# A change to a kernel

A Trainium2 kernel in raw Bass. Each change is traced through the code before it is run; then its result is given, and at the end why.

## The inputs

The reference program's inputs, by name, type and shape:

~~~text
x: float32 [256, 512]
src: int32 [4096]
dst: int32 [4096]
edge_weight: float32 [4096]
L0_gnn_weight: float32 [512, 512]
L0_gnn_bias: float32 [512]
L0_mix_Wq: float32 [512, 512]
L0_mix_bq: float32 [512]
L0_mix_Wk: float32 [512, 512]
L0_mix_bk: float32 [512]
L0_mix_Wv: float32 [512, 512]
L0_mix_bv: float32 [512]
L0_mix_Wp: float32 [512, 512]
L0_mix_bp: float32 [512]
L0_ffn_r_w1: float32 [512, 128]
L0_ffn_r_b1: float32 [128]
L0_ffn_r_w2: float32 [128, 3]
L0_ffn_r_b2: float32 [3]
L0_ffn_wq0: float32 [512, 512]
L0_ffn_wk0: float32 [512, 512]
L0_ffn_wv0: float32 [512, 512]
L0_ffn_wo0: float32 [512, 512]
L0_ffn_wq1: float32 [512, 512]
L0_ffn_wk1: float32 [512, 256]
L0_ffn_wv1: float32 [512, 256]
L0_ffn_wo1: float32 [512, 512]
L0_ffn_wq2: float32 [512, 512]
L0_ffn_wk2: float32 [512, 64]
L0_ffn_wv2: float32 [512, 64]
L0_ffn_wo2: float32 [512, 512]
L1_gnn_Wm: float32 [512, 256]
L1_gnn_bm: float32 [256]
L1_gnn_W1: float32 [512, 128]
L1_gnn_b1: float32 [128]
L1_gnn_gamma: float32 [128]
L1_gnn_beta: float32 [128]
L1_gnn_W2: float32 [128, 512]
L1_gnn_b2: float32 [512]
L1_mix_Wq: float32 [512, 512]
L1_mix_Wk: float32 [512, 512]
L1_mix_Wv: float32 [512, 512]
L1_mix_Wo: float32 [512, 512]
L1_mix_omega_q: float32 [64, 64]
L1_mix_omega_k: float32 [64, 64]
L1_ffn_router_w1: float32 [128, 512]
L1_ffn_router_b1: float32 [128]
L1_ffn_router_w2: float32 [8, 128]
L1_ffn_router_b2: float32 [8]
L1_ffn_norm_s_w: float32 [512]
L1_ffn_norm_s_b: float32 [512]
L1_ffn_norm_t_w: float32 [512]
L1_ffn_norm_t_b: float32 [512]
L1_ffn_sp_in_w: float32 [4, 1536, 512]
L1_ffn_sp_in_b: float32 [4, 1536]
L1_ffn_sp_out_w: float32 [4, 512, 512]
L1_ffn_sp_out_b: float32 [4, 512]
L1_ffn_tq_w: float32 [4, 512, 512]
L1_ffn_tq_b: float32 [4, 512]
L1_ffn_tk_w: float32 [4, 512, 512]
L1_ffn_tk_b: float32 [4, 512]
L1_ffn_tv_w: float32 [4, 512, 512]
L1_ffn_tv_b: float32 [4, 512]
L1_ffn_tp_w: float32 [4, 512, 512]
L1_ffn_tp_b: float32 [4, 512]
L1_ffn_cross_in_w: float32 [1536, 512]
L1_ffn_cross_in_b: float32 [1536]
L1_ffn_cross_out_w: float32 [512, 512]
L1_ffn_cross_out_b: float32 [512]
L1_ffn_norm_mlp_w: float32 [512]
L1_ffn_norm_mlp_b: float32 [512]
L1_ffn_mlp_w1: float32 [2048, 512]
L1_ffn_mlp_b1: float32 [2048]
L1_ffn_mlp_w2: float32 [512, 2048]
L1_ffn_mlp_b2: float32 [512]
~~~

## The kernel

This version passes the check below. Parts that the changes do not touch are left out, as marked.

~~~python
from contextlib import ExitStack
import numpy as np
import concourse.bass as bass
from concourse import mybir
ALU = mybir.AluOpType
ACT = mybir.ActivationFunctionType
AX = mybir.AxisListType
F32 = mybir.dt.float32
BF16 = mybir.dt.bfloat16
I32 = mybir.dt.int32
F32R = mybir.dt.float32r
P = 128
# ... lines 13 to 15 left out
NT = N // P
DC = D // P
HP = H // 2
HID = 128
E = 4096
EC = E // P
# ... lines 22 to 29 stand in the diff
SCALE = 0.125
MASKED = -1e30
RAW = 12
SPLIT = 4
ROWS = 4
WEIGHTS = (["mix_v", "mix_k", "mix_q", "gnn", "mix_p", "ffn_q", "ffn_k", "ffn_v", "ffn_o", "graph",
# ... lines 36 to 38 left out
STATIC = [w for w in WEIGHTS if w.split("_")[0] not in ("ffn", "sp", "tm")]
PART = {"q": 0, "k": 1, "v": 2, "o": 3}
BIAS_ROWS = ["mix_v", "mix_k", "gnn", "mix_p", "graph_in", "graph_out", "sp_v", "tm_v", "cr_v", "cr_o", "down"]
ROW_BEFORE = {"mix_k": ["mix_v", "mix_k"], "mix_q": ["gnn", "mix_p"], "graph": ["graph_in", "graph_out"],
# ... lines 43 to 54 left out
def meanwhile(a, p):
    jobs = MEANWHILE.get(a, [])
# ... lines 57 to 64 left out
JOBS = (["gateT"] + both("xT0", "mix_v", "mix_k", "mix_q", "gnn") + both("mix.kv") + ["mix.den"]
# ... lines 66 to 81 left out
ROW_DONE = {"mix_k": "mix_k.1", "mix_v": "mix_v.1", "gnn": "mix_p.1", "mix_p": "mix_p.1", "graph_in": "g.hid",
            "graph_out": "g.out.1", "sp_v": "sp_v.1", "tm_v": "tm_v.1", "cr_v": "cr_v.1", "cr_o": "cr_o.1",
            "down": "down.1"}
FIRST_CONSTS, IOTA_CONST, ALL_CONSTS = 3, 4, 16
LOW_ON_VECTOR = [4 * WEIGHTS.index(w) + c for w, cs in (("mix_v", (1, 3)), ("mix_q", (1, 3)), ("ffn_q", (1, 3)),
                                                        ("ffn_k", (1, 3)), ("per_o", (1,)), ("sp_q", (1, 3)),
                                                        ("sp_k", (1, 3))) for c in cs]
LOW_ON_POOL = [k for k in range(4 * len(WEIGHTS)) if k not in LOW_ON_VECTOR]
HIGH = both("xT0", "mix.oT", "xT1", "ffn.oT", "xT2", "g.msg", "per.oT", "sp.oT", "tm.oT", "cr.oT")
LN_IN0, LN_FFN, LN_IN1, LN_GRAPH, LN_X3, LN_Z, LN_MLP = range(7)
def build(nc, x, edges, gate, cols, rows, router_rows, routers, omegas, weights, ffn_w, sp_w, tm_w,
          sp_cols, tm_cols, sp_row, tm_row, out):
    with ExitStack() as ctx:
        def sb(name, shape, dt=F32):
            return ctx.enter_context(nc.sbuf_tensor(name, shape, dt))
        def sem(name):
            return ctx.enter_context(nc.semaphore(name))
# ... lines 99 to 105 left out
        XT = [sb(f"XT{i}", [P, DC, N], F32R) for i in range(2)]
        with ExitStack() as counting:
            hot_odd = counting.enter_context(nc.sbuf_tensor("hot_odd", [P, EG, 4, N], F32R))
# ... lines 109 to 115 left out
        with ExitStack() as early:
# ... lines 117 to 121 left out
            with ExitStack() as counting:
                hot_even = counting.enter_context(nc.sbuf_tensor("hot_even", [P, EG, 4, N], F32R))
# ... lines 124 to 135 left out
        router_w = sb("router_w", [P, 2, DC * HID])
        col = sb("col", [P, NCOLS])
        scol = sb("scol", [P, 3 * DC])
        tcol = sb("tcol", [P, 3 * DC])
        rrow = sb("rrow", [1, 16])
        desc = sb("desc", [1, 4])
# ... lines 142 to 148 stand in the diff
        gmax = sb("gmax", [P, 4])
        bn = sb("bn", [P, NT, 6])
        mv = sb("mv", [P, NT, 2])
        ve = sb("ve", [P, NT])
        rstd = sb("rstd", [P, NT])
        half = sb("half", [P, NT])
# ... lines 155 to 168 left out
        hot = big[:, :].bitcast(BF16).rearrange("p (b c k n) -> p b c k n", b=2, c=EG, k=4)
        hotlo = big2[:, :].bitcast(BF16).rearrange("p (b c n) -> p b c n", b=2, c=EG)
        hot6, hot7 = [b[:, :, :].rearrange("p a n -> p (a n)").bitcast(BF16).rearrange("p (c k n) -> p c k n", c=EG, k=4)
                      for b in (PR, PT)]
        hotlo6, hotlo7 = [b[:, :, :].rearrange("p t n -> p (t n)").bitcast(BF16).rearrange("p (c n) -> p c n", c=EG)
# ... lines 174 to 186 left out
        SP, TM = XT, XT2
# ... lines 188 to 193 left out
        raw_loaded = [sem(f"raw_loaded{i}") for i in range(RAW)]
        high_done = sem("high_done")
        low_done = [sem("low_by_pool"), sem("low_by_vector")]
        high_taken = sem("high_taken")
        full_form = sem("full_form")
        split_high = sem("split_high")
        split_low = sem("split_low")
        q_high, q_low, k_high = sem("q_high"), sem("q_low"), sem("k_high")
        row_loaded = [sem(f"row_loaded{i}") for i in range(ROWS)]
        full = [sem(f"bank_full{i}") for i in range(ROTATING)]
        read = [sem(f"bank_read{i}") for i in range(ROTATING)]
        acc_full, acc_read = sem("acc_full"), sem("acc_read")
        x_loaded = [sem(f"x_loaded{t}") for t in range(NT)]
        edges_loaded, params_loaded = sem("edges_loaded"), sem("params_loaded")
# ... lines 208 to 214 stand in the diff
        ln_var, ln_rstd, ln_out = sem("ln_var"), sem("ln_rstd"), sem("ln_out")
        biases_added, graph_biased = sem("biases_added"), sem("graph_biased")
        deg_ready, dinv_ready = sem("deg_ready"), sem("dinv_ready")
        adj_ready, att_ready = sem("adj_ready"), sem("att_ready")
        phi_in, phi_exp, phi_ready = sem("phi_in"), sem("phi_exp"), sem("phi_ready")
        score_max = sem("score_max")
        logit_max, logit_exp, route_ready = sem("logit_max"), sem("logit_exp"), sem("route_ready")
        out_ready, out_stored = sem("out_ready"), sem("out_stored")
        dve_step = sem("dve_step")
# ... lines 224 to 233 left out
        def quarter(w, c):
            return 4 * WEIGHTS.index(w) + c
        def low_ready(eng, k):
            if k in LOW_ON_VECTOR:
                eng.wait_ge(low_done[1], LOW_ON_VECTOR.index(k) + 1)
            else:
                eng.wait_ge(low_done[0], LOW_ON_POOL.index(k) + 1)
# ... lines 241 to 243 left out
        def high_out(eng, job):
            eng.wait_ge(high_taken, HIGH.index(job) + 1)
        def hots(g):
            if g < DEFERRED:
                return (hot_odd if g % 2 else hot_even), None
            if g < 6:
                return hot[:, g % 2, :, :, :], hotlo[:, g % 2, :, :]
            return (hot6, hotlo6) if g == 6 else (hot7, hotlo7)
# ... lines 252 to 258 left out
        def row(name):
            return rslot[:, BIAS_ROWS.index(name) % ROWS, :]
# ... lines 261 to 264 left out
        def token(t):
            return slice(t * P, (t + 1) * P)
        block = ctx.enter_context(nc.Block())
        @block.sync
        def _(sp):
            for t in range(NT):
                sp.dma_start(X[:, t, :], x[t * P:(t + 1) * P, :]).then_inc(x_loaded[t], 16)
            index = {}
            def load_row(name):
                i = BIAS_ROWS.index(name)
                if i >= ROWS:
                    stored(sp, ROW_DONE[BIAS_ROWS[i - ROWS]])
                if name == "sp_v":
                    src = sp_row[bass.ds(index["sp"], 1), :]
                elif name == "tm_v":
                    src = tm_row[bass.ds(index["tm"], 1), :]
                else:
                    j = STATIC_ROWS.index(name)
                    src = rows[j:j + 1, :]
                sp.dma_start(row(name), src.partition_broadcast(P)).then_inc(row_loaded[i % ROWS], 16)
            def load_weight(w):
                family, part = (w.split("_") + [""])[:2]
# ... lines 287 to 298 left out
            for w in WEIGHTS:
# ... lines 300 to 317 left out
                if w == "mix_p":
                    sp.dma_start(router_w[:, :, :], routers).then_inc(params_loaded, 16)
                    sp.dma_start(rrow[:, :], router_rows).then_inc(params_loaded, 16)
                    sp.wait_ge(consts, ALL_CONSTS)
# ... lines 322 to 330 left out
        def _(pe):
# ... lines 332 to 387 left out
            def both_tiles(w, src):
                pss = [take(f"{w}.{t}") for t in range(NT)]
                for c in range(DC + LAG):
                    if c < DC:
                        pe.wait_ge(high_done, quarter(w, c) + 1)
                        for t in range(NT):
                            mm(pss[t][:, :], src[0][:, c, token(t)], parts(quarter(w, c))[0], start=c == 0, stop=False)
# ... lines 395 to 401 left out
                    for t in range(NT):
                        mm(pss[t][:, :], src[0][:, b, token(t)], low, start=False, stop=False)
                        last = mm(pss[t][:, :], src[1][:, b, token(t)], high, start=False, stop=b == DC - 1)
                        if b == DC - 1:
                            last.then_inc(full_of(f"{w}.{t}"), 1)
            def both_halves(w, src):
                pss = [take(f"{w}.{j}") for j in range(2)]
                def passes(c, w_part, x_part, begin=False):
                    for j in range(2):
                        for f in range(2):
                            last = mm(pss[j][:, f * N:(f + 1) * N],
                                      parts(quarter(w, c))[w_part][:, token(2 * j + f)], src[x_part][:, c, :],
                                      start=begin and f == 0, stop=False, skip_group_check=True)
# ... lines 415 to 448 left out
            def two_chunks(prefix, src, n):
                pss = [take(f"{prefix}.{j}") for j in range(2)]
                for t in range(NT):
                    pe.wait_ge(ln_out, 2 * n + t + 1)
                    for j in range(2):
                        for f in range(2):
                            at = f * N + t * P
                            last = transpose(pss[j][:, at:at + P], src[:, t, token(2 * j + f)], ident[:, :])
                        if t == NT - 1:
                            last.then_inc(full_of(f"{prefix}.{j}"), 1)
            def graph_w(at, n):
# ... lines 460 to 470 stand in the diff
                    for t in range(NT):
                        src = h[:, c, 0, token(t)]
                        mm(acc[t][:, :], src, h[:, c, 1:3, :], start=g == c == 0, stop=False, skip_group_check=True)
# ... lines 474 to 493 stand in the diff
                    last.then_inc(sums_full, 1)
            def linear_sums(name, kphi, first):
                pe.wait_ge(phi_ready, first + 2)
                for i in range(2):
                    ps = take(f"{name}.kv.{i}")
                    for p in range(2):
                        for t in range(NT):
                            last = mm(ps[:, p * (P + 1):(p + 1) * (P + 1)], kphi[:, t, token(2 * i + p)],
                                      V[:, t, 2 * i + p, :], start=t == 0, stop=t == NT - 1)
                    last.then_inc(full_of(f"{name}.kv.{i}"), 1)
            def linear_products(name, qphi, first):
# ... lines 505 to 510 left out
                for t in range(NT):
                    for p in range(HP):
                        at = t * H + 2 * p
                        last = mm(ps[:, at:at + 2], qphi[:, p, token(t)], KS[:, p, :], start=True, stop=True)
                last.then_inc(full_of(f"{name}.den"), 1)
                for t in range(NT):
                    ps = take(f"{name}.num.{t}")
                    for p in range(HP):
                        last = mm(ps[:, token(p)], qphi[:, p, token(t)], KV[:, p, :], start=True, stop=True)
                    last.then_inc(full_of(f"{name}.num.{t}"), 1)
            def heads_to_features(name):
                for t in range(NT):
# ... lines 523 to 525 left out
                    if name in ATTENTIONS:
                        pe.wait_ge(acc_read, 1 + 2 * ATTENTIONS.index(name) + t + 1)
                    else:
                        stored(pe, f"{name}.num.{t}")
                    for c in range(DC):
                        last = transpose(ps[:, token(c)], O[:, t, token(c)], ident[:, :])
                    last.then_inc(full_of(f"{name}.oT.{t}"), 1)
            def router_hidden(n):
# ... lines 534 to 536 left out
                for c in range(DC):
                    last = mm(ps[:, 0:1], router_w[:, n, token(c)], pool_c[:, c:c + 1], start=c == 0, stop=c == DC - 1)
# ... lines 539 to 545 left out
            def attention(name):
                a, causal = ATTENTIONS.index(name), name == "tm"
                def scores(pair):
# ... lines 549 to 559 left out
                    if not causal:
                        for t in range(NT):
                            at, last_tile = slice(t * N, (t + 1) * N), t == NT - 1
                            for q, k in ((0, 0), (0, 1), (1, 0)):
                                for i in range(2):
                                    last = mm(pss[i][:, at], halves_of(QR[q], token(t))[i],
                                              halves_of(KR[k], slice(None))[i], start=t == q == k == 0, stop=q == 1,
                                              skip_group_check=True)
# ... lines 568 to 570 left out
                    for t in range(NT):
                        for i in range(2):
                            mm(pss[i][:, t * N:t * N + (t + 1) * P], halves_of(Q, token(t))[i],
                               halves_of(K, slice(0, (t + 1) * P))[i], start=t == 0, stop=False, skip_group_check=True)
                    for i in range(2):
                        for t in range(NT):
                            last = mm(pss[i][:, t * N + t * P:t * N + (t + 1) * P], ident16[:, :], mask16[:, :],
                                      start=False, stop=True, skip_group_check=True)
                        last.then_inc(full_of(f"{name}.s{pair[i]}"), 1)
                def turn_probs(h):
                    stored(pe, f"{name}.s{h}")
                    ps = take(f"{name}.t{h}")
                    for i, (k, q) in enumerate([(0, 0), (0, 1), (1, 1)] + [(1, 0)] * (not causal)):
                        last = transpose(ps[:, token(i)], PR[:, h % 4, q * N + k * P:q * N + (k + 1) * P], ident[:, :])
                    last.then_inc(full_of(f"{name}.t{h}"), 1)
                def values(h):
# ... lines 587 to 591 left out
                    for t in range(NT):
                        o = acc[t][:, 64 * h:64 * h + 64]
                        first = pt[:, token(t)]
                        last = mm(o, first, V[:, 0, h // 2, lo:lo + 64], start=True, stop=causal and t == 0)
                        if not (causal and t == 0):
                            last = mm(o, pt[:, token(3 - t)], V[:, 1, h // 2, lo:lo + 64], start=False, stop=True)
# ... lines 598 to 619 left out
            pe.wait_ge(consts, FIRST_CONSTS)
# ... lines 621 to 625 left out
            to_features("xT0", XN, LN_IN0)
            for t in range(NT):
                high_out(pe, f"xT0.{t}")
            for _ in both_tiles("mix_v", XT):
                for t in range(NT):
                    stored(pe, f"xT0.{t}")
            edge_group(0)
            for t in range(NT):
                per_token("mix_k", XT, t)
            edge_group(1)
            for j in range(2):
                per_feature("mix_q", XT, j)
            edge_group(2)
            for t in range(NT):
                per_token("gnn", XT, t)
            edge_group(3)
            pe.wait_ge(consts, ALL_CONSTS)
            for t in range(NT):
                stored(pe, f"mix_v.{t}")
# ... lines 645 to 651 stand in the diff
                ps = take(job)
                for t in range(NT):
                    for u in range(NT):
                        last = transpose(ps[:, u * N + t * P:u * N + (t + 1) * P], table[:, t, token(u)], ident[:, :])
                last.then_inc(full_of(job), 1)
            pe.wait_ge(acc_read, 1)
            turn_table("cntT", cnt)
            for t in range(NT):
                per_token("mix_p", OT, t, "mix.oT")
            pe.wait_ge(adj_ready, 1)
            for u in range(NT):
                stored(pe, f"gnn.{u}")
            for t in range(NT):
                ps = take(f"adj.{t}")
# ... lines 666 to 678 stand in the diff
            for j in range(2):
                per_feature("ffn_k", XT, j)
            pe.wait_ge(att_ready, 1)
            turn_table("attT", att)
            for t in range(NT):
                per_token("ffn_v", XT, t)
# ... lines 685 to 692 left out
            for t in range(NT):
                high_out(pe, f"xT2.{t}")
                for c in range(DC):
                    for i, part in enumerate(graph_w(c * N, N)):
                        mm(ps[:, t * N:(t + 1) * N], XT[0][:, c, token(t)], part, start=t == c == i == 0, stop=False,
                           skip_group_check=True)
                stored(pe, f"xT2.{t}")
                for c in range(DC):
                    last = mm(ps[:, t * N:(t + 1) * N], XT[1][:, c, token(t)], graph_w(c * N, N)[0], start=False,
                              stop=c == DC - 1, skip_group_check=True)
                if t == 0:
                    values_0 = take("per_v.0")
                    with_high(values_0, "per_v", XT, 0)
                    turn_tile("xT2", XN, LN_IN1, 1)
                    with_low(values_0, "per_v", XT, 0)
            last.then_inc(full_of("g.feat"), 1)
            for j in range(2):
                per_feature("per_k", XT, j)
            stored(pe, "g.feat")
            stored(pe, "attT")
            for i, table in enumerate((attT, att)):
                ps = take(f"g.msg.{i}")
                for f in range(2):
                    for u in range(NT):
                        last = mm(ps[:, f * N:(f + 1) * N], mfeat[:, u, token(f)], table[:, u, :], start=u == 0,
                                  stop=u == NT - 1)
                last.then_inc(full_of(f"g.msg.{i}"), 1)
            per_token("per_v", XT, 1)
# ... lines 721 to 723 left out
            for t in range(NT):
                for c in range(DC):
                    last = three(ps[:, token(t)], of(msg, slice(None), c, token(t)), graph_w(DC * N + c * HID, HID),
                                 c == 0, c == DC - 1)
            last.then_inc(full_of("g.hid"), 1)
            for j in range(2):
                per_feature("per_q", XT, j)
            pe.wait_ge(ln_out, 2 * LN_GRAPH + 2)
            ps = take("g.zT")
            for t in range(NT):
                last = transpose(ps[:, token(t)], hgr[:, t, :], ident[:, :])
# ... lines 735 to 737 left out
            for job, lhs in (("kf", K), ("kn", ksq)):
                for t in range(NT):
                    ps = take(f"per.{job}.{t}")
                    for p in range(HP):
                        last = mm(ps[:, token(p)], lhs[:, p, token(t)], omega[:, 1, :] if job == "kf" else halves[:, :],
# ... lines 743 to 773 left out
            for _ in both_halves("sp_q", XT):
                pe.wait_ge(split_low, 3)
            for j in range(2):
                per_feature("sp_k", XT, j)
            for t in range(NT):
                per_token("sp_v", XT, t)
# ... lines 780 to 803 left out
            fresh_features("up_0", ["up.0", "up.1"], XT, lambda i: pe.wait_ge(split_high, 9 + i),
                           lambda i: stored(pe, f"xT4.{i}"))
            for j in range(2, FC // 2):
                per_feature(f"up_{j // 2}", XT, j, f"up.{j}")
            for t in range(NT):
                ps = take(f"down.{t}")
                for c in range(FC):
# ... lines 811 to 814 left out
                    last = three(ps[:, :], of(G, slice(None), c, token(t)), parts(quarter("down_0", c)), c == 0,
# ... lines 816 to 818 left out
        def _(dve):
# ... lines 820 to 825 left out
            def row_there(name):
                i = BIAS_ROWS.index(name)
# ... lines 828 to 833 left out
            def ln_apply(n, t, src, dst, width=D):
                dve.wait_ge(ln_rstd, 2 * n + t + 1)
                v.tensor_scalar(dst[:, t, 0:width], src[:, t, 0:width], mv[:, t, 0:1], rstd[:, t:t + 1],
                                ALU.subtract, ALU.mult).then_inc(ln_out, 1)
            def weighted_hots(g, cs=range(EG)):
                hots_free(dve, g)
                h, _ = hots(g)
                for c in cs:
                    e = g * EG + c
# ... lines 843 to 850 stand in the diff
                for c in range(EG):
                    for kind in range(2):
                        last = v.tensor_scalar(h[:, c, kind, :], iota16[:, :], edge_f[:, kind, g * EG + c:g * EG + c + 1],
                                               None, ALU.is_equal)
                last.then_inc(hots_plain, 1)
            def weight_low(w):
                for c in range(DC):
                    k = quarter(w, c)
                    if k in LOW_ON_VECTOR:
                        dve.wait_ge(high_done, k + 1)
                        hi, lo = parts(k)
                        v.tensor_tensor(lo, wraw[:, k % RAW, :], hi.bitcast(F32), ALU.subtract).then_inc(low_done[1], 1)
            def turned_low(prefix, pair, t):
                job = f"{prefix}.{t}"
                high_out(dve, job)
                v.tensor_tensor(pair[1][:, :, token(t)], bank(job)[:, :].rearrange("p (c n) -> p c n", c=DC),
                                pair[0][:, :, token(t)].bitcast(F32), ALU.subtract).then_inc(read_of(job), 1)
# ... lines 868 to 897 left out
            def linear_out(name):
# ... lines 899 to 902 left out
                for t in range(NT):
                    job = f"{name}.num.{t}"
                    filled(dve, job)
                    v.tensor_tensor(by_head(O[:, t, :]), by_head(bank(job)[:, :]),
                                    den[:, t, :].unsqueeze(2).broadcast_to([P, H, 64]), ALU.mult)\
# ... lines 908 to 914 left out
            def route(n, k, groups):
# ... lines 916 to 929 left out
                for i in range(groups):
                    last = v.scalar_tensor_tensor(hit[:, i * k:(i + 1) * k], lg[:, i * k:(i + 1) * k],
                                                  r[:, 26 + i:27 + i], desc[:, 4 - k:4], ALU.is_ge, ALU.mult)
# ... lines 933 to 935 left out
            def spatial_low():
                for j in range(2):
                    job = f"sp_o.{j}"
                    dve.wait_ge(split_high, 5 + j)
                    for f in range(2):
                        c = 2 * j + f
                        last = v.scalar_tensor_tensor(SP[1][:, c, :], bank(job)[:, f * N:(f + 1) * N],
                                                      scol[:, 2 * DC + c:2 * DC + c + 1], SP[0][:, c, :].bitcast(F32),
                                                      ALU.add, ALU.subtract)
                    last.then_inc(read_of(job), 1)
            def attention(name):
                a, causal = ATTENTIONS.index(name), name == "tm"
# ... lines 948 to 967 left out
                for t in range(NT):
                    v.tensor_tensor(by_head(O[:, t, :]), by_head(acc[t][:, :]),
                                    rprob[:, t, :].unsqueeze(2).broadcast_to([P, H, 64]), ALU.mult).then_inc(acc_read, 1)
# ... lines 971 to 975 left out
            def scaled_query(job, j, bias):
                filled(dve, job)
                for f in range(2):
                    last = v.tensor_scalar(Q[:, 2 * j + f, :], bank(job)[:, f * N:(f + 1) * N], bias(2 * j + f), SCALE,
                                           ALU.add, ALU.mult)
                last.then_inc(read_of(job), 1)
            def query_low(name, j):
                dve.wait_ge(q_high, 2 * SPLIT_SCORES.index(name) + j + 1)
                v.tensor_tensor(chunks(QR[1], j), chunks(Q, j), chunks(QR[0], j).bitcast(F32), ALU.subtract)\
                    .then_inc(q_low, 1)
            def key_low(name, j, bias):
                job = f"{name}_k.{j}"
                dve.wait_ge(k_high, 2 * SPLIT_SCORES.index(name) + j + 1)
                for f in range(2):
                    c = 2 * j + f
                    last = v.scalar_tensor_tensor(KR[1][:, c, :], bank(job)[:, f * N:(f + 1) * N], bias(c),
                                                  KR[0][:, c, :].bitcast(F32), ALU.add, ALU.subtract)
                last.then_inc(read_of(job), 1)
            def scale_shift(job, dst, j, w, b):
                filled(dve, job)
                for f in range(2):
                    c = 2 * j + f
                    last = v.tensor_scalar(dst[:, c, :], bank(job)[:, f * N:(f + 1) * N], column(w, c), column(b, c),
                                           ALU.mult, ALU.add)
                return last
            def low_of(pair, whole, j, high):
                dve.wait_ge(split_high, high)
                return v.tensor_tensor(chunks(pair[1], j), whole, chunks(pair[0], j).bitcast(F32), ALU.subtract)
# ... lines 1004 to 1010 stand in the diff
            stored(dve, "gateT")
            v.tensor_scalar(gmax[:, 2:3], gmax[:, 1:2], 0.0, -1.0, ALU.max, ALU.mult).then_inc(gate_neg, 1)
            for t in range(NT):
                dve.wait_ge(x_loaded[t], 16)
                ln_stats(LN_IN0, t, X)
            for t in range(NT):
# ... lines 1017 to 1043 stand in the diff
                job = f"mix_q.{j}"
                filled(dve, job)
                for f in range(2):
                    last = v.tensor_scalar(PR[:, 2 + j, f * N:(f + 1) * N], bank(job)[:, f * N:(f + 1) * N],
# ... lines 1048 to 1061 stand in the diff
            for t in range(NT):
                last = v.tensor_scalar(cnt[:, t, :], acc[t][:, 0:N], 1.0, None, ALU.min)
            last.then_inc(acc_read, 1)
            dve.wait_ge(acc_read, 1)
            for t in range(NT):
                turned_low("mix.oT", OT, t)
# ... lines 1068 to 1072 left out
            for t in range(NT):
                last = v.tensor_tensor(adj[:, t, token(t)], adj[:, t, token(t)], ident[:, :], ALU.add)
# ... lines 1075 to 1077 left out
            for t in range(NT):
                last = v.tensor_scalar(adj[:, t, :], adj[:, t, :], dinv[:, t:t + 1], None, ALU.mult)
            last.then_inc(adj_ready, 1)
            def add_adj(t):
                job = f"adj.{t}"
                filled(dve, job)
                v.scalar_tensor_tensor(X[:, t, :], bank(job)[:, :], dinv[:, t:t + 1], X[:, t, :], ALU.mult, ALU.add)\
# ... lines 1085 to 1100 left out
            for t in range(NT):
                turned_low("xT1", XT, t)
            for w in ("ffn_q", "ffn_k"):
                weight_low(w)
# ... lines 1105 to 1108 left out
            for t in range(NT):
                last = v.tensor_scalar(att[:, t, :], att[:, t, :], rsum[:, t:t + 1], None, ALU.mult)
            last.then_inc(att_ready, 1)
            for j in range(2):
                job = f"ffn_q.{j}"
                dve.wait_ge(q_high, j + 1)
                v.scalar_tensor_tensor(chunks(QR[1], j), by_chunk(job), SCALE, chunks(QR[0], j).bitcast(F32), ALU.mult,
                                       ALU.subtract).then_inc(read_of(job), 1)
            for j in range(2):
                job = f"ffn_k.{j}"
                dve.wait_ge(k_high, j + 1)
                v.tensor_tensor(chunks(KR[1], j), by_chunk(job), chunks(KR[0], j).bitcast(F32), ALU.subtract)\
# ... lines 1121 to 1124 left out
            for t in range(NT):
                turned_low("ffn.oT", OT, t)
            for t in range(NT):
                add_to_x(f"ffn_o.{t}")
                ln_stats(LN_IN1, t, X)
                if t:
                    turned_low("xT2", XT, 0)
# ... lines 1132 to 1166 left out
            def exp_out(u, dst):
                dve.wait_ge(phi_exp, 4 + u + 1)
                v.scalar_tensor_tensor(dst, PT[:, u, :], 1e-8, PR[:, u, :], ALU.max, ALU.mult).then_inc(phi_ready, 1)
# ... lines 1170 to 1207 left out
            for j in range(2):
                low_of(XT, chunks(xsf, j), j, 1 + j).then_inc(split_low, 1)
# ... lines 1210 to 1230 left out
            for t in range(NT):
                turned_low("sp.oT", OT, t)
            attention("tm")
            for t in range(NT):
                turned_low("tm.oT", OT, t)
# ... lines 1236 to 1255 left out
            for t in range(NT):
                turned_low("cr.oT", OT, t)
# ... lines 1258 to 1272 left out
            for j in range(2):
                low_of(XT, chunks(xsf, j), j, 9 + j).then_inc(read_of(f"xT4.{j}"), 1)
            for other in (XN[:, :, :], row_there("down").unsqueeze(1).broadcast_to([P, NT, D])):
                link(v.tensor_tensor(X[:, :, :], X[:, :, :], other, ALU.add))
            for j in range(FC // 2):
                stored(dve, f"up.{j}")
                link(v.tensor_copy(chunks(G[0], j), gf[j % 4]))
                v.tensor_tensor(chunks(G[1], j), gf[j % 4], chunks(G[0], j).bitcast(F32), ALU.subtract)\
# ... lines 1281 to 1286 left out
        def _(act):
            s = nc.scalar
            def round_quarter(k):
                act.wait_ge(raw_loaded[k % RAW], 16 * (k // RAW + 1))
                i, c = divmod(k, 4)
                if c == 0 and i >= SPLIT:
                    filled(act, LAST_JOB[WEIGHTS[i - SPLIT]])
                s.copy(parts(k)[0], wraw[:, k % RAW, :]).then_inc(high_done, 1)
# ... lines 1295 to 1312 stand in the diff
                        e = g * EG + c
                        last = s.activation(o, h[:, c, 1, :], ACT.Copy, scale=ew[:, 1 + i, e:e + 1])
                last.then_inc(hots_scaled, 1)
            def turned_high(prefix, pair, tiles=range(NT)):
                for t in tiles:
# ... lines 1318 to 1321 left out
                    s.copy(pair[0][:, :, token(t)], bank(job)[:, :].rearrange("p (c n) -> p c n", c=DC))\
# ... lines 1323 to 1330 left out
            def attention(name, *meanwhile):
                a, causal = ATTENTIONS.index(name), name == "tm"
                quarters = [quarter(w, c) for w in meanwhile for c in range(DC)]
                for h in range(H):
# ... lines 1335 to 1337 left out
                    for t in range(NT):
                        keys = P if causal and t == 0 else N
                        last = s.activation(PR[:, h % 4, t * N:t * N + keys], bank(f"{name}.s{h}")[:, t * N:t * N + keys],
                                            ACT.Exp, bias=nmax[:, h, t:t + 1], accum_out=psum_[:, h, t:t + 1])
                    last.then_inc(read_of(f"{name}.s{h}"), 1)
                    round_quarter(quarters[h])
            def shifted(job, dst, bias, j, scale=1.0):
                for f in range(2):
                    c = 2 * j + f
                    last = s.activation(dst[:, c, :], bank(job)[:, f * N:(f + 1) * N], ACT.Identity, bias=bias(c),
                                        scale=scale if isinstance(scale, float) else scale(c))
                return last
            def scaled(job, dst, j, square=None):
                filled(act, job)
                flat = lambda ap: ap[:, 2 * j:2 * j + 2, :].rearrange("p c n -> p (c n)")
                last = s.activation(flat(dst), bank(job)[:, :], ACT.Copy, scale=SCALE)
                if square is not None:
                    last = s.activation(flat(square), bank(job)[:, :], ACT.Square, scale=SCALE)
# ... lines 1356 to 1360 left out
            def key_high(name, bias):
                for j in range(2):
                    filled(act, f"{name}_k.{j}")
                    shifted(f"{name}_k.{j}", KR[0], bias, j).then_inc(k_high, 1)
            def take_whole(job, dst, view=lambda ap: ap):
                filled(act, job)
                s.copy(dst, view(bank(job)[:, :])).then_inc(read_of(job), 1)
            act.dma_start(edge_i[:, :, :], edges).then_inc(edges_loaded, 16)
            act.dma_start(ew[:, 0, :], gate).then_inc(edges_loaded, 16)
            act.wait_ge(gate_neg, 1)
# ... lines 1371 to 1398 stand in the diff
            s.activation(hid_c[:, :], bank("r0.hid")[:, 0:1], ACT.Relu, bias=column("r0_b1"), scale=1.0 / N)\
                .then_inc(read_of("r0.hid"), 1)
            act.wait_ge(logit_max, 1)
            s.activation(r[:, 8:8 + K0], r[:, 0:K0], ACT.Exp, bias=r[:, 32:33], accum_out=r[:, 34:35]).then_inc(logit_exp, 1)
            weight_high("ffn_q")
            weight_high("ffn_k")
            act.wait_ge(sums_full, 1)
            for t in range(NT):
                last = s.activation(att[:, t, :], acc[t][:, N:], ACT.Copy, accum_out=rowsum[:, t:t + 1])
            last.then_inc(row_sum, 1)
            weight_high("ffn_v")
            for j in range(2):
                filled(act, f"ffn_q.{j}")
                s.activation(QR[0][:, 2 * j:2 * j + 2, :].rearrange("p c n -> p (c n)"), bank(f"ffn_q.{j}")[:, :], ACT.Copy,
                             scale=SCALE).then_inc(q_high, 1)
# ... lines 1414 to 1418 left out
            weight_high("ffn_o")
            take_whole("ffn_v.0", V[:, 0, :, 0:P], by_pair)
            weight_high("graph")
            attention("ffn", "per_k", "per_v")
            turned_high("ffn.oT", OT)
            turned_high("xT2", XT, [0])
            weight_high("per_q")
            turned_high("xT2", XT, [1])
# ... lines 1427 to 1439 left out
            weight_high("per_o")
            turned_high("per.oT", OT)
            filled(act, "r1.hid")
            s.activation(hid_c[:, :], bank("r1.hid")[:, 0:1], ACT.Gelu, bias=column("r1_b1"),
                         scale=1.0 / N).then_inc(read_of("r1.hid"), 1)
            act.wait_ge(logit_max, 2)
            s.activation(r[:, 8:8 + 2 * K1], r[:, 0:2 * K1], ACT.Exp, bias=r[:, 32:33], accum_out=r[:, 34:35])\
                .then_inc(logit_exp, 1)
            for j in range(2):
# ... lines 1449 to 1451 left out
                shifted(f"xT3.{j}", XT[0], lambda c: column("ns_b", c), j, lambda c: column("ns_w", c))\
                    .then_inc(split_high, 1)
            for w in ("sp_q", "sp_k"):
                weight_high(w)
# ... lines 1456 to 1458 left out
            weight_high("sp_v")
            query_high("sp")
            weight_high("tm_q")
            act.wait_ge(scol_loaded, 16)
            key_high("sp", lambda c: scol[:, DC + c:DC + c + 1])
            weight_high("tm_k")
# ... lines 1465 to 1476 left out
            weight_high("cr_v")
# ... lines 1478 to 1481 left out
            weight_high("cr_o")
            key_high("cr", lambda c: column("cr_bk", c))
            weight_high("up_0")
            attention("cr", "up_1", "up_2")
            turned_high("cr.oT", OT)
            weight_high("up_3")
            for j in range(2):
# ... lines 1489 to 1491 left out
                shifted(f"xT4.{j}", XT[0], lambda c: column("nm_b", c), j, lambda c: column("nm_w", c))\
                    .then_inc(split_high, 1)
            for j in range(FC // 2):
# ... lines 1495 to 1498 left out
                for f in range(2):
                    last = s.activation(gf[j % 4][:, f, :], bank(job)[:, f * N:(f + 1) * N], ACT.Gelu,
                                        bias=column("up_b", 2 * j + f))
                last.then_inc(read_of(job), 1)
                if j % 2:
                    weight_high(f"down_{j // 2}")
        @block.gpsimd
        def _(pool):
            g = nc.gpsimd
            made = [0]
            def make(ins):
                made[0] += 1
                ins.then_inc(consts, 1)
                pool.wait_ge(consts, made[0])
# ... lines 1513 to 1521 left out
            def weight_low(w):
                for c in range(DC):
                    k = quarter(w, c)
                    if k in LOW_ON_POOL:
                        pool.wait_ge(high_done, k + 1)
                        hi, lo = parts(k)
                        g.tensor_tensor(lo, wraw[:, k % RAW, :], hi.bitcast(F32), ALU.subtract).then_inc(low_done[0], 1)
                        low_ready(pool, k)
            def source_hots(n, cs=range(EG)):
                hots_free(pool, n)
                for c in cs:
                    e = n * EG + c
                    g.tensor_scalar(hots(n)[0][:, c, 0, :], iota16[:, :], edge_f[:, 0, e:e + 1], None, ALU.is_equal)\
                        .then_inc(hots_src, 1)
                    pool.wait_ge(hots_src, e + 1)
# ... lines 1537 to 1539 left out
            make(g.iota(iota16[:, :], [[1, N]], base=0, channel_multiplier=0, allow_small_or_imprecise_dtypes=True))
            assert made[0] == IOTA_CONST
            pool.wait_ge(dst_ready, 1)
            source_hots(0, range(2))
            rsqrt(LN_IN0)
            source_hots(0, range(2, EG))
            weight_low("mix_v")
# ... lines 1547 to 1555 stand in the diff
            make(g.affine_select(out=mask16[:, :], in_=mask16[:, :], compare_op=ALU.is_ge, fill=MASKED, base=0,
                                 pattern=[[-1, P]], channel_multiplier=1))
            make(g.memset(V[:, :, :, P:P + 1], 1.0))
            make(g.memset(halves[:, :], 0.0))
            for b in range(2):
                s = slice(64 * b, 64 * b + 64)
                make(g.memset(halves[s, s], 1.0))
            make(g.memset(KV[:, :, :], 0.0))
            make(g.memset(KS[:, :, :], 0.0))
# ... lines 1565 to 1570 stand in the diff
                for t in range(NT):
                    g.tensor_tensor(X[:, t, :], X[:, t, :], row(name), ALU.add).then_inc(biases_added, 1)
                    pool.wait_ge(biases_added, NT * i + t + 1)
            pool.wait_ge(deg_ready, 1)
            g.tensor_tensor(dinv[:, :], deg[:, :], half[:, :], ALU.pow).then_inc(dinv_ready, 1)
            pool.wait_ge(dinv_ready, 1)
            rsqrt(LN_FFN)
            for w in ("ffn_q", "ffn_k", "ffn_v", "ffn_o", "graph", "per_k", "per_v"):
                weight_low(w)
            rsqrt(LN_IN1)
            weight_low("per_q")
            rsqrt(LN_GRAPH)
            slot = BIAS_ROWS.index("graph_out")
# ... lines 1584 to 1589 left out
            weight_low("per_o")
            rsqrt(LN_X3)
            rsqrt(LN_Z)
            for w in ("sp_q", "sp_k", "sp_v", "tm_q", "tm_k", "tm_v", "sp_o", "cr_q", "tm_o", "cr_k", "cr_v", "cr_o",
                      "up_0", "up_1", "up_2"):
                weight_low(w)
            rsqrt(LN_MLP)
            for w in ("up_3", "down_0", "down_1", "down_2", "down_3"):
                weight_low(w)
# ... lines 1599 to 1603 left out
def kernel(**inputs):
# ... lines 1605 to 1611 left out
    static = {"mix_k": i[m0 + "Wk"], "mix_v": i[m0 + "Wv"], "mix_q": i[m0 + "Wq"], "mix_p": i[m0 + "Wp"],
              "gnn": i["L0_gnn_weight"], "per_k": i[m1 + "Wk"], "per_v": i[m1 + "Wv"], "per_q": i[m1 + "Wq"],
# ... lines 1614 to 1623 left out
    arrays = {
        "x": i["x"],
        "edges": np.stack([i["src"].reshape(P, EC), i["dst"].reshape(P, EC)], axis=1),
        "gate": i["edge_weight"].reshape(P, EC),
# ... lines 1628 to 1664 left out
~~~

## The check

Each version is built for the chip and then run in the instruction-level simulator with its race detector on. The run must end, and the outputs must be finite and agree with the reference within bounds. A version can fail by a data race, a semaphore race, a deadlock, NaN or inf, wrong values, a read of memory that it has not written, or a refusal by the build. The simulator fills memory that was never written with NaN and refuses most reads of bytes that still belong to an earlier tile.

## Change 1, to the kernel above

~~~diff
--- before.py
+++ after.py
@@ -22,8 +22,9 @@
 EG = 4
 GROUPS = EC // EG
 DEFERRED = 5
-PLAIN = 4
-SCALED = 5
+PLAIN_ORDER = [4, 6, 7, 5]
+SCALED_ORDER = [6, 7, 5]
+SQUARED = {(0, 1): 0, (1, 1): 1, (2, 1): 2, (2, 0): 3, (3, 1): 4, (3, 0): 5}
 FC = 4 * D // P
 K0, K1 = 3, 4
 EPS = 1e-5
@@ -142,7 +143,7 @@
         iota16 = sb("iota16", [P, N], BF16)
         edge_i = sb("edge_i", [P, 2, EC], I32)
         sq16 = sb("sq16", [P, 2, EG, N], BF16)
-        edge_f = sb("edge_f", [P, 3, EC])
+        edge_f = sb("edge_f", [P, 4, EC])
         ew = sb("ew", [P, 4, EC])
         ew16 = sb("ew16", [P, 2, EC], BF16)
         ewr = sb("ewr", [P, 2, EC], F32R)
@@ -208,7 +209,8 @@
         scol_loaded, tcol_loaded = sem("scol_loaded"), sem("tcol_loaded")
         consts = sem("consts")
         gate_max, gate_neg, gate_exp = sem("gate_max"), sem("gate_neg"), sem("gate_exp")
-        hots_src, hots_dst, hots_weighted = sem("hots_src"), sem("hots_dst"), sem("hots_weighted")
+        hots_src, hots_squared, hots_weighted = sem("hots_src"), sem("hots_squared"), sem("hots_weighted")
+        weight_parts, hots_first = sem("weight_parts"), sem("hots_first")
         hots_plain, hots_scaled = sem("hots_plain"), sem("hots_scaled")
         hots_used, counts_full, sums_full = sem("hots_used"), sem("counts_full"), sem("sums_full")
         dst_ready, sq_ready, row_sum, pool_read = sem("dst_ready"), sem("sq_ready"), sem("row_sum"), sem("pool_read")
@@ -460,11 +462,14 @@
                 i = WEIGHTS.index("graph") % SPLIT
                 return [part[:, i, at // D, at % D:at % D + n] for part in (wh, wl)]
             def edge_group(g):
-                if g < PLAIN:
-                    pe.wait_ge(hots_src, EG * (g + 1))
-                    pe.wait_ge(hots_dst, g + 1)
+                if g in PLAIN_ORDER:
+                    pe.wait_ge(hots_plain, PLAIN_ORDER.index(g) + 1)
                 else:
-                    pe.wait_ge(hots_plain, g - PLAIN + 1)
+                    if (g, 0) not in SQUARED:
+                        pe.wait_ge(hots_src, EG * (g + 1))
+                    pe.wait_ge(hots_squared, max(SQUARED.get((g, kind), 0) for kind in range(2)) + 1)
+                if g == 0:
+                    pe.wait_ge(hots_first, 1)
                 pe.wait_ge(hots_weighted, g + 1)
                 h, _ = hots(g)
                 for c in range(EG):
@@ -474,20 +479,20 @@
                         last = mm(acc[t][:, N:], src, h[:, c, 3, :], start=False, stop=False, skip_group_check=True)
                 last.then_inc(hots_used, 1)
             def edge_counts(g):
-                pe.wait_ge(hots_plain, g - PLAIN + 1)
+                pe.wait_ge(hots_plain, PLAIN_ORDER.index(g) + 1)
                 h, _ = hots(g)
                 for c in range(EG):
                     for t in range(NT):
                         last = mm(acc[t][:, 0:N], h[:, c, 0, token(t)], h[:, c, 1, :], start=False,
-                                  stop=g == GROUPS - 1 and c == EG - 1, skip_group_check=True)
-                if g == GROUPS - 1:
+                                  stop=g == PLAIN_ORDER[-1] and c == EG - 1, skip_group_check=True)
+                if g == PLAIN_ORDER[-1]:
                     last.then_inc(counts_full, 1)
             def edge_sums(g, cs):
-                pe.wait_ge(hots_scaled, g - SCALED + 1)
+                pe.wait_ge(hots_scaled, SCALED_ORDER.index(g) + 1)
                 h, hlo = hots(g)
                 for c in cs:
                     for t in range(NT):
-                        src, end = h[:, c, 0, token(t)], g == GROUPS - 1 and c == EG - 1
+                        src, end = h[:, c, 0, token(t)], g == SCALED_ORDER[-1] and c == EG - 1
                         for part in (h[:, c, 2, :], h[:, c, 3, :], hlo[:, c, :]):
                             last = mm(acc[t][:, N:], src, part, start=False, stop=False, skip_group_check=True)
                 if end:
@@ -645,7 +650,7 @@
             linear_sums("mix", kphi_m, 0)
             edge_group(4)
             linear_products("mix", qphi_m, 0)
-            for g in range(5, GROUPS):
+            for g in PLAIN_ORDER[1:]:
                 edge_counts(g)
             heads_to_features("mix")
             def turn_table(job, table):
@@ -666,13 +671,13 @@
                 for u in range(NT):
                     last = mm(ps[:, :], adj[:, u, token(t)], hg[:, u, :], start=u == 0, stop=u == NT - 1)
                 last.then_inc(full_of(f"adj.{t}"), 1)
-            edge_sums(5, range(EG))
+            edge_sums(6, range(EG))
             to_features("xT1", XN, LN_FFN)
-            edge_sums(6, range(1))
+            edge_sums(7, range(1))
             router_hidden(0)
             router_logits(0)
-            edge_sums(6, range(1, EG))
-            edge_sums(7, range(EG))
+            edge_sums(7, range(1, EG))
+            edge_sums(5, range(EG))
             for _ in both_halves("ffn_q", XT):
                 for t in range(NT):
                     stored(pe, f"xT1.{t}")
@@ -843,8 +848,7 @@
                     for i in range(2):
                         last = v.tensor_scalar(h[:, c, 2 + i, :], iota16[:, :], edge_f[:, 1, e:e + 1],
                                                ewr[:, i, e:e + 1].bitcast(F32), ALU.is_equal, ALU.mult)
-                if c == EG - 1:
-                    last.then_inc(hots_weighted, 1)
+                last.then_inc(hots_weighted, 1)
             def plain_hots(g):
                 hots_free(dve, g)
                 h, _ = hots(g)
@@ -1004,7 +1008,7 @@
             dve.wait_ge(edges_loaded, 32)
             v.tensor_reduce(gmax[:, 0:1], ew[:, 0, :], AX.X, ALU.max).then_inc(gate_max, 1)
             v.tensor_copy(edge_f[:, 0:2, :], edge_i[:, :, :])
-            v.tensor_scalar(edge_f[:, 2, :], edge_i[:, 1, :], -1.0, None, ALU.mult).then_inc(dst_ready, 1)
+            v.tensor_scalar(edge_f[:, 2:4, :], edge_i[:, :, :], -1.0, None, ALU.mult).then_inc(dst_ready, 1)
             dve.wait_ge(dst_ready, 1)
             filled(dve, "gateT")
             v.tensor_reduce(gmax[:, 1:2], bank("gateT")[:, 0:P], AX.X, ALU.max).then_inc(read_of("gateT"), 1)
@@ -1017,27 +1021,28 @@
                 ln_apply(LN_IN0, t, X, XN)
             dve.wait_ge(gate_exp, 1)
             link(v.tensor_copy(ewr[:, 0, :], ew[:, 1, :]))
-            v.tensor_tensor(ewr[:, 1, :], ew[:, 1, :], ewr[:, 0, :].bitcast(F32), ALU.subtract)
+            v.tensor_tensor(ewr[:, 1, :], ew[:, 1, :], ewr[:, 0, :].bitcast(F32), ALU.subtract).then_inc(weight_parts, 1)
+            dve.wait_ge(weight_parts, 1)
+            dve.wait_ge(consts, IOTA_CONST)
+            weighted_hots(0, range(2))
+            for t in range(NT):
+                turned_low("xT0", XT, t)
+            weight_low("mix_v")
             link(v.tensor_copy(ew16[:, 0, :], ew[:, 1, :]))
             link(v.tensor_tensor(ew[:, 2, :], ew[:, 1, :], ew16[:, 0, :], ALU.subtract))
             link(v.tensor_copy(ew16[:, 1, :], ew[:, 2, :]))
             link(v.tensor_tensor(ew[:, 3, :], ew[:, 2, :], ew16[:, 1, :], ALU.subtract))
-            dve.wait_ge(consts, IOTA_CONST)
-            weighted_hots(0, range(2))
-            for t in range(NT):
-                turned_low("xT0", XT, t)
-            weight_low("mix_v")
-            weighted_hots(0, range(2, EG))
+            weighted_hots(1)
             for t in range(NT):
                 value_row(t, "mix_v")
-            weighted_hots(1)
             weight_low("mix_q")
+            weighted_hots(2)
             for t in range(NT):
                 job = f"mix_k.{t}"
                 filled(dve, job)
                 v.tensor_tensor(PR[:, t, :], bank(job)[:, :], row_there("mix_k"), ALU.add).then_inc(read_of(job), 1)
                 elu_in(t, job)
-            weighted_hots(2)
+            weighted_hots(3)
             for t in range(NT):
                 elu_out(t, kphi_m[:, t, :])
             for j in range(2):
@@ -1048,14 +1053,13 @@
                                            column("mix_bq", 2 * j + f), None, ALU.add)
                 last.then_inc(read_of(job), 1)
                 elu_in(2 + j, job)
-            weighted_hots(3)
+            plain_hots(4)
             for j in range(2):
                 elu_out(2 + j, qphi_m[:, 2 * j:2 * j + 2, :].rearrange("p c n -> p (c n)"))
-            plain_hots(4)
             weighted_hots(4)
             dve.wait_ge(consts, ALL_CONSTS)
             diagonals("mix")
-            for g in range(PLAIN + 1, GROUPS):
+            for g in PLAIN_ORDER[1:]:
                 plain_hots(g)
             linear_out("mix")
             dve.wait_ge(counts_full, 1)
@@ -1295,18 +1299,30 @@
             def weight_high(w):
                 for c in range(DC):
                     round_quarter(quarter(w, c))
-            def target_hots(g):
-                if g >= 2:
-                    act.wait_ge(hots_dst, g - 1)
+            def squared_hots(g, kind):
+                u = SQUARED[g, kind]
+                if u >= 2:
+                    act.wait_ge(hots_squared, u - 1)
                 for c in range(EG):
                     e = g * EG + c
-                    last = s.activation(sq16[:, g % 2, c, :], iota16[:, :], ACT.Square, bias=edge_f[:, 2, e:e + 1])
+                    last = s.activation(sq16[:, u % 2, c, :], iota16[:, :], ACT.Square, bias=edge_f[:, 2 + kind, e:e + 1])
                 last.then_inc(sq_ready, 1)
-                act.wait_ge(sq_ready, g + 1)
+                act.wait_ge(sq_ready, u + 1)
                 hots_free(act, g)
-                s.activation(hots(g)[0][:, :, 1, :], sq16[:, g % 2, :, :], ACT.Relu, bias=1.0, scale=-1.0).then_inc(hots_dst, 1)
+                s.activation(hots(g)[0][:, :, kind, :], sq16[:, u % 2, :, :], ACT.Relu, bias=1.0, scale=-1.0)\
+                    .then_inc(hots_squared, 1)
+            def weighted_hots(g, cs):
+                act.wait_ge(hots_squared, SQUARED[g, 1] + 1)
+                act.wait_ge(weight_parts, 1)
+                h, _ = hots(g)
+                for c in cs:
+                    e = g * EG + c
+                    for i in range(2):
+                        last = s.activation(h[:, c, 2 + i, :], h[:, c, 1, :].bitcast(F32), ACT.Copy,
+                                            scale=ewr[:, i, e:e + 1].bitcast(F32))
+                last.then_inc(hots_first, 1)
             def scaled_hots(g):
-                act.wait_ge(hots_plain, g - PLAIN + 1)
+                act.wait_ge(hots_plain, PLAIN_ORDER.index(g) + 1)
                 h, hlo = hots(g)
                 for c in range(EG):
                     for i, o in enumerate((h[:, c, 2, :], h[:, c, 3, :], hlo[:, c, :])):
@@ -1371,28 +1387,31 @@
             s.activation(ew[:, 1, :], ew[:, 0, :], ACT.Exp, bias=gmax[:, 2:3]).then_inc(gate_exp, 1)
             act.wait_ge(consts, IOTA_CONST)
             act.wait_ge(dst_ready, 1)
-            target_hots(0)
+            squared_hots(0, 1)
             for c in range(2):
                 round_quarter(quarter("mix_v", c))
+            weighted_hots(0, range(2, EG))
             turned_high("xT0", XT)
             for c in range(2, 4):
                 round_quarter(quarter("mix_v", c))
             weight_high("mix_k")
-            target_hots(1)
+            squared_hots(1, 1)
             weight_high("mix_q")
+            for kind in (1, 0):
+                squared_hots(2, kind)
+            weight_high("gnn")
             for u in range(2):
                 elu_exp(u)
-            target_hots(2)
-            weight_high("gnn")
+            for kind in (1, 0):
+                squared_hots(3, kind)
             for u in range(2, 4):
                 elu_exp(u)
-            target_hots(3)
             for t in range(NT):
                 take_whole(f"gnn.{t}", hg[:, t, :])
             weight_high("mix_p")
-            scaled_hots(5)
+            scaled_hots(6)
             turned_high("mix.oT", OT)
-            for g in range(6, GROUPS):
+            for g in SCALED_ORDER[1:]:
                 scaled_hots(g)
             turned_high("xT1", XT)
             filled(act, "r0.hid")
@@ -1547,9 +1566,7 @@
             weight_low("mix_k")
             source_hots(1)
             weight_low("mix_q")
-            source_hots(2)
             weight_low("gnn")
-            source_hots(3)
             make(g.iota(desc[:, :], [[-1, 4]], base=4, channel_multiplier=0, allow_small_or_imprecise_dtypes=True))
             diagonal(ident16)
             make(g.memset(mask16[:, :], 0.0))
@@ -1565,6 +1582,7 @@
             make(g.memset(omega[:, :, :], 0.0))
             assert made[0] == ALL_CONSTS
             weight_low("mix_p")
+            pool.wait_ge(hots_plain, len(PLAIN_ORDER))
             for i, name in enumerate(("gnn", "mix_p")):
                 slot = BIAS_ROWS.index(name)
                 pool.wait_ge(row_loaded[slot % ROWS], 16 * (slot // ROWS + 1))
~~~

### Trace

**Step 1. Inventory, in diff order.**
- Constants: PLAIN_ORDER [4,6,7,5], SCALED_ORDER [6,7,5], SQUARED with six uses.
- `edge_f` grows from [P,3,EC] to [P,4,EC].
- Semaphores: `hots_dst` goes; `hots_squared`, `weight_parts`, `hots_first` arrive.
- PE `edge_group`, `edge_counts`, `edge_sums`: new wait values and new last group for stop and increments.
- PE: counts in order 6,7,5; sums in order 6,7,5.
- DVE `weighted_hots`: increments on every call.
- DVE: negates both index planes; splits `ewr`, then `ew16`/`ew` later; hot builds move earlier.
- ACT: `squared_hots(g, kind)`, a new `weighted_hots`, `scaled_hots` indices, new program order.
- Pool: source hots for groups 2 and 3 removed; a wait on `hots_plain` before the bias adds.

**Step 2. `edge_f`.** The new write is `edge_f[:, 2:4, :]` from `edge_i * -1`, so plane 2 is -src and plane 3 is -dst. `squared_hots` uses bias `edge_f[:, 2 + kind, ...]`: kind 0 takes -src, kind 1 takes -dst. ACT waits `dst_ready` ≥ 1 first. The growth is EC*4 = 128 bytes per partition. In bf16 the square of 1 is 1 and larger squares stay above 1, so Relu(1 - sq) is exactly 1 or 0.

**Step 3. `hots_squared` counts.** ACT issues (0,1),(1,1),(2,1),(2,0),(3,1),(3,0), matching uses 0 to 5.
- Use 0: no reuse wait; `sq_ready` ≥ 1; Relu makes the count 1.
- Use 3: waits `hots_squared` ≥ 2, which covers use 1, the previous reader of sq16 slot 1.
- Use 5: waits ≥ 4, covering use 3; final count 6.

PE waits 1, 2, 4, 6 for groups 0 to 3. For groups 0 and 1, (g,0) is absent, so PE also waits `hots_src` ≥ 4 and ≥ 8, both reached by pool's two source groups. Groups 2 and 3 have both kinds from ACT. Every count matches.

**Step 4. Group 0 split between DVE and ACT.** Does any quarter of kinds 2 and 3 stay unwritten? DVE writes c 0,1; ACT writes c 2,3. DVE's call raises `hots_weighted` to 1 and ACT raises `hots_first` to 1; PE waits for both. The five DVE calls give 1 to 5, matching `g + 1` for groups 0 to 4.

ACT reads kind 1 after `hots_squared` ≥ 1. It reads both planes of `ewr` after `weight_parts` ≥ 1: plane 1 carries that increment, and plane 0 was written under `link`. What `link` waits for stands in unprinted lines, but the second `ewr` instruction already needs plane 0 through it. ACT Copy with a per-partition scale is legal: ScalarE takes [128,1] pointer operands in SBUF. Multiplying 1 or 0 by a rounded part is exact.

DVE's `weighted_hots` reads `ewr` only after `dve.wait_ge(weight_parts, 1)`. The Trainium skill says of the Vector engine that a same-engine read-after-write needs a semaphore or similar; this wait supplies it.

**Step 5. The delayed `ew` split.** `ew[:, 2]` and `ew[:, 3]` now come after `weight_low("mix_v")`. Their reader, `scaled_hots`, waits `hots_plain` ≥ 2 or more, whose increments come far later on DVE and behind the links. No early read.

**Step 6. Can the early front deadlock?** ACT stops in `weighted_hots(0, range(2, EG))` for `weight_parts`. DVE reaches that increment after `gate_exp` (earlier on ACT), the loads, and `ln_rstd` from pool. Pool needs only `dst_ready`, its constant and statistics. DVE then builds c 0,1 and waits in `turned_low("xT0")` for ACT, which has passed. The chain moves.

**Step 7. Hot buffer reuse.** The body of `hots_free` is left out. With two f32r buffers, group g needs `hots_used` ≥ g-1.
- DVE `weighted_hots(2)` needs group 0 used; PE does this after mix_v, with no mix_k read by DVE required.
- DVE `weighted_hots(3)` needs group 1 used, issued on PE after mix_k, whose banks DVE has just read.
- DVE `plain_hots(4)` needs group 2 used: PE edge_group(2) follows mix_q, whose banks are read before this point. It needs `hots_squared` ≥ 4 and `hots_weighted` ≥ 3, both earlier. ACT builds (2,*) before elu_exp(0), after group 0 is used.
- ACT (3,*) needs group 1 used, then runs elu_exp(2), which DVE awaits later in `elu_out(2 + j)`.

Does the earlier `weight_high("gnn")` block ACT? gnn is index 3, below SPLIT, so no bank wait. Its raw slots 0 to 3 await mix_v's low parts, which pool and DVE produce earlier. No cycle.

**Step 8. Plain and scaled orders.** DVE emits 4, then 6,7,5: `hots_plain` 1 to 4. PE waits 1 for group 4, then 2,3,4. ACT scales 6,7,5 with the same waits, giving `hots_scaled` 1,2,3; PE sums wait 1 for 6, 2 for 7 (both calls), 3 for 5. `counts_full` and `sums_full` hang on group 5 c=3, the last one issued in each loop; TensorE matmuls complete in program order, so they cover all groups. `end` is false for group 6 and both group 7 calls, true only at the last c of group 5.

PSUM: DVE reads `acc` after `counts_full`; PE waits `acc_read` ≥ 1 before the tables and the sums, so the shared bank is not touched at once.

**Step 9. Aliased storage.** Groups 6 and 7 sit in PR and PT. DVE's `elu_out` reads of these precede `plain_hots(6)` on DVE, and each waited for `phi_exp`, so ACT's exp work is finished. `scaled_hots(6)` now runs before `turned_high("mix.oT", OT)`, writing `hotlo6` sooner. Could `hotlo6` cover something still live? Its base and the allocation layout are left out, so this stays open. Its shape, 4*256 bf16 = 2048 bytes, fits one NT-by-N table. Group 5 in `big` stays live until `sums_full`. ACT waits for that before it writes `att` and `QR`; other users of `big` are unprinted.

**Step 10. Pool.** With the source hots removed, groups 2 and 3 no longer read `hots_src`. The new wait `hots_plain` ≥ 4 sits after ALL_CONSTS and `weight_low("mix_p")`. DVE needs ALL_CONSTS before diagonals, already made. DVE's plain groups need no bias add from any printed line, and mix_p's high parts come from ACT before `scaled_hots`. It finishes.

**Step 11. Weighing.** Counts, orders and stop points agree, and no cycle appears. The riskiest new access is ACT's read of `ewr` and write of group 0's c 2,3, closed by `act.wait_ge(weight_parts, 1)` and `pe.wait_ge(hots_first, 1)`. The remaining doubt is a race through aliases of `hotlo6` or `big`, which the printed lines do not show. The forecast is a pass.

Verdict before the run: it passes the check (chance of passing: 79 in 100).

### Result

The version passed the check. It also gave the right result on a Trainium2 chip.

## Why change 1 passed

A near version failed with a data race:

~~~text
RaceCondition: Single-core race (core 0)
READ(ewr) without proper synchronization with prior op WRITE(ewr) which is DVE instruction #15, but this READ is only synchronized with DVE instructions through #14.
Prior Instruction I-3543 : DVE TensorTensor wait:S[dve_step]>=5 out=[dt.float32r@ewr_set+32:[[64, 128], [1, 32]]] in=[dt.float32@ew_set+32:[[128, 128], [1, 32]], dt.float32@ewr_set:[[64, 128], [1, 32]]] op=AluOpType.subtract  update:S[weight_parts]++1
[cut]
~~~

From that version to this one:

~~~diff
--- before.py
+++ after.py
@@ -1023,4 +1023,5 @@
             link(v.tensor_copy(ewr[:, 0, :], ew[:, 1, :]))
             v.tensor_tensor(ewr[:, 1, :], ew[:, 1, :], ewr[:, 0, :].bitcast(F32), ALU.subtract).then_inc(weight_parts, 1)
+            dve.wait_ge(weight_parts, 1)
             dve.wait_ge(consts, IOTA_CONST)
             weighted_hots(0, range(2))
~~~

The tightest spot is DVE's own read of `ewr` plane 1. `weighted_hots(0, range(2))` takes `ewr[:, i, e:e + 1].bitcast(F32)` as a scalar operand, and the change puts it almost directly behind the subtract that writes `ewr[:, 1, :]`. In the kernel before the change, the linked `ew16`/`ew` instructions stood between them, and their waits, on later work of the same queue, covered the subtract. This change moves those links behind `weight_low("mix_v")`.

What replaces them is `.then_inc(weight_parts, 1)` with `dve.wait_ge(weight_parts, 1)`. The near version has the increment but not the DVE wait. Its message names I-3543, DVE instruction #15, the subtract, as the prior write, and says the read is synchronized only through #14, likely the linked copy into plane 0. The reader is not named; likely it is the first `i == 1` `tensor_scalar`, since ACT's reader has its own `act.wait_ge(weight_parts, 1)`.

The deciding rule, from the message and the Vector engine skill page, is that program order on DVE does not make a read-after-write safe. That page also measures that one intervening DVE op removes the stale read, and the `i == 0` op stands between here; so harm on a chip from the near version is unclear, not run.

The trace in hindsight. The forecast was right. Step 4 decided it: it quotes `dve.wait_ge(weight_parts, 1)` and gives the same-engine read-after-write rule, which is exactly what the near version lacks. Step 11 ranks ACT's read of `ewr` as riskiest; the DVE read is the one the near run caught. Recounted and correct: 128 added bytes, `hots_squared` to 6 with PE waits 1, 2, 4, 6, five `hots_weighted` increments, `hots_plain` to 4, `hots_scaled` to 3. Step 7 rested on the unprinted body of `hots_free`, step 9 on unprinted layouts and on the unprinted `elu_out`, and step 4 on the unprinted `link`. The pass settles the doubt over `hotlo6` and `big` for the checker; the correct chip result showed no harm from it.

To carry over. When a change moves linked or waited instructions away from between a Vector write and a Vector read of the same bytes, check that the read still has a wait covering that write, even when both are on one queue and another engine's reader already waits.
